# A change to a kernel

A Trainium2 kernel in Tile for eight cores. Each change is traced through the code before it is run; then its result is given, and at the end why.

## The inputs

The reference program's inputs, by name, type and shape, before any split over the cores:

~~~text
L0_attn_x: bfloat16 [2, 512, 512]
L0_attn_in_proj_w: bfloat16 [18560, 512]
L0_attn_conv_w: bfloat16 [10240, 1, 4]
L0_attn_conv_b: bfloat16 [10240]
L0_attn_dt_bias: bfloat16 [128]
L0_attn_A_log: bfloat16 [128]
L0_attn_D: bfloat16 [128]
L0_attn_norm_w: bfloat16 [8192]
L0_attn_out_proj_w: bfloat16 [512, 8192]
L0_ffn_W: bfloat16 [512, 512]
L0_ffn_b: bfloat16 [512]
L0_ffn_A: bfloat16 [16, 16, 512]
L0_ffn_B: bfloat16 [16, 512, 16]
L0_ffn_probs: bfloat16 [16]
~~~

## The kernel

This version passes the check below.

~~~python
import numpy as np
import ml_dtypes
from concourse import mybir, bass
import concourse.tile as tile
F = mybir.ActivationFunctionType
A = mybir.AluOpType
BF = mybir.dt.bfloat16
F32 = mybir.dt.float32
SH = ("core_a", "core_b", "hbm")
EPS = 1e-5
def input_shard_spec():
    return {
        "L0_attn_dt_bias": (SH,),
        "L0_attn_A_log": (SH,),
        "L0_attn_D": (SH,),
        "L0_attn_norm_w": (SH,),
        "L0_attn_out_proj_w": (None, SH),
    }
def _consts():
    i = np.arange(128)
    ident = (i[:, None] == i[None, :])
    t1 = (i[:, None] <= i[None, :])
    t2 = (i[:, None] > i[None, :])
    ones = np.ones((128, 128))
    m = np.arange(32)
    s0 = (m[None, :] == (i % 16)[:, None])
    s1 = ((m[None, :] - 16) == (i % 16)[:, None])
    c = np.concatenate([ident, t1, t2, ones, s0, s1], axis=1).astype(np.float32)
    h = np.arange(16)
    nd = -((i[:, None] % 16) == h[None, :]).astype(np.float32) * (i[:, None] < 48)
    nd = np.repeat(nd[:, :, None], 128, axis=2).reshape(128, 2048)
    mk = np.tile(np.where(i[:, None] > i[None, :], -1e37, 0.0), (1, 4))
    c = np.concatenate([c, mk.astype(np.float32)], axis=1)
    return c.astype(ml_dtypes.bfloat16), nd.astype(ml_dtypes.bfloat16)
def kernel(tc, ins, outs):
    nc = tc.nc
    V, S, G, T, SY = nc.vector, nc.scalar, nc.gpsimd, nc.tensor, nc.sync
    out = outs[0]
    x = ins["L0_attn_x"]
    W = ins["L0_attn_in_proj_w"]
    cwd = ins["L0_attn_conv_w"]
    cbd = ins["L0_attn_conv_b"]
    pid = SY.partition_id()
    cst_np, nd_np = _consts()
    cst_d = nc.inline_tensor(cst_np, name="cst_tab")
    nd_d = nc.inline_tensor(nd_np, name="nd_tab")
    GRP = [list(range(8))]
    with tc.sbuf_pool(name="sb", bufs=1) as sb, \
            tc.sbuf_pool(name="wk", bufs=2) as wk, \
            tc.psum_pool(name="ps", bufs=1) as ps:
        recv = [sb.tile([128, 1024], BF, name=f"recv{z}") for z in range(4)]
        every_t = sb.tile([128, 8, 512], BF, name="every")
        every = [every_t[z * 32:(z + 1) * 32] for z in range(4)]
        cc_cm = tc.collective(replica_groups=GRP, shared_outs=[r[:] for r in recv] + [every_t[:]], sems=8)
        cc = cc_cm.__enter__()
        def pmm(dt=F32, shape=(128, 512), tag="mm", bufs=3):
            return ps.tile(list(shape), dt, name="p_" + tag, tag=tag, bufs=bufs)
        cst = sb.tile([128, 1088], BF, name="cst")
        SY.dma_start(out=cst[:], in_=cst_d[:, :])
        ident, t1, t2, ones = (cst[:, k * 128:(k + 1) * 128] for k in range(4))
        mask4 = cst[:, 576:1088]
        sel = [cst[:, 512:544], cst[:, 544:576]]
        def stage():
            return wk.tile([128, 4, 512], BF, name="stg", tag="stg", bufs=4)
        xts = [stage(), stage()]
        for hf in range(2):
            for b in range(2):
                q = hf * 4 + b * 2
                S.dma_start(out=xts[hf][:, b * 2:b * 2 + 2, :], in_=x[b, hf * 256:(hf + 1) * 256, :].rearrange("(a p) d -> p a d", p=128))
        wsts = {}
        w0 = stage()
        SY.dma_start(out=w0[0:16, 2, :], in_=W[bass.ds(pid * 16 + 18432, 16), :])
        SY.dma_start(out=w0[:, 0:1, :], in_=W[bass.ds(pid * 128 + 16384, 128), :].rearrange("(a p) d -> p a d", p=128))
        SY.dma_start(out=w0[:, 1:2, :], in_=W[bass.ds(pid * 128 + 17408, 128), :].rearrange("(a p) d -> p a d", p=128))
        wsts.update({8: w0[:, 0], 9: w0[:, 1], 18: w0[:, 2]})
        for j, base in ((0, 8192), (10, 0)):
            for i in range(2):
                w = stage()
                SY.dma_start(out=w[:], in_=W[bass.ds(pid * 1024 + base + i * 512, 512), :].rearrange("(a p) d -> p a d", p=128))
                wsts.update({j + i * 4 + k: w[:, k] for k in range(4)})
        cw = sb.tile([128, 10, 4], BF, name="cw")
        SY.dma_start(out=cw[:, 0:8, :], in_=cwd[bass.ds(pid * 1024, 1024), :, :].rearrange("(a p) o k -> p a (o k)", p=128))
        SY.dma_start(out=cw[:, 8:9, :], in_=cwd[bass.ds(pid * 128 + 8192, 128), :, :].rearrange("(a p) o k -> p a (o k)", p=128))
        SY.dma_start(out=cw[:, 9:10, :], in_=cwd[bass.ds(pid * 128 + 9216, 128), :, :].rearrange("(a p) o k -> p a (o k)", p=128))
        cb = sb.tile([1, 1280], BF, name="cb")
        SY.dma_start(out=cb[0:1, 0:1024], in_=cbd[bass.ds(pid * 1024, 1024)].unsqueeze(0))
        SY.dma_start(out=cb[0:1, 1024:1152], in_=cbd[bass.ds(pid * 128 + 8192, 128)].unsqueeze(0))
        SY.dma_start(out=cb[0:1, 1152:1280], in_=cbd[bass.ds(pid * 128 + 9216, 128)].unsqueeze(0))
        small = sb.tile([128, 3, 16], BF, name="small")
        S.dma_start(out=small[:, 0, :], in_=ins["L0_attn_dt_bias"][:].partition_broadcast(128))
        S.dma_start(out=small[:, 1, :], in_=ins["L0_attn_A_log"][:].partition_broadcast(128))
        S.dma_start(out=small[:, 2, :], in_=ins["L0_attn_D"][:].partition_broadcast(128))
        drhs = [sb.tile([128, 2048], BF, name=f"drhs{i}") for i in range(2)]
        for i in range(2):
            S.dma_start(out=drhs[i][:], in_=nd_d[:, :])
        osts = []
        for i in range(2):
            o = stage()
            S.dma_start(out=o[:].rearrange("p (a x) c -> p a (x c)", a=2), in_=ins["L0_attn_out_proj_w"][i * 256:(i + 1) * 256, :].rearrange("(a p) c -> p a c", p=128))
            osts.append(o[:].rearrange("p (a x) c -> p a (x c)", a=2))
        nw8 = sb.tile([8, 128], BF, name="nw8")
        S.dma_start(out=nw8[:], in_=ins["L0_attn_norm_w"][:].rearrange("(a p) -> a p", p=128))
        fw = stage()
        S.dma_start(out=fw[:], in_=ins["L0_ffn_W"][:, :].rearrange("(a p) d -> p a d", p=128))
        fA = sb.tile([128, 2, 512], BF, name="fA")
        S.dma_start(out=fA[:], in_=ins["L0_ffn_A"][:, :, :].rearrange("e r d -> (e r) d").rearrange("(a p) d -> p a d", p=128))
        fB = sb.tile([128, 4, 16, 16], BF, name="fB")
        for a in range(4):
            S.dma_start(out=fB[:, a, :, :], in_=ins["L0_ffn_B"][:, a * 128:(a + 1) * 128, :].rearrange("e p r -> p e r"))
        fbias = sb.tile([1, 512], BF, name="fbias")
        S.dma_start(out=fbias[:], in_=ins["L0_ffn_b"][:].unsqueeze(0))
        probs = sb.tile([128, 16], BF, name="probs")
        S.dma_start(out=probs[:], in_=ins["L0_ffn_probs"][:].partition_broadcast(128))
        xr = sb.tile([32, 4, 512], BF, name="xr")
        for b in range(2):
            SY.dma_start(out=xr[b * 16:(b + 1) * 16, :, :], in_=x[b, :, :].rearrange("(z q p) d -> q p z d", q=8, p=16)[bass.ds(pid, 1), :, :, :].rearrange("q p z d -> (q p) z d"))
        mhalf = sb.tile([128, 1], F32, name="mhalf")
        V.memset(mhalf[:], -0.5)
        WT = sb.tile([128, 4, 2320], BF, name="WT")
        xnT = sb.tile([128, 4, 1024], BF, name="xnT")
        def w_transpose(tiles, width):
            n = len(tiles)
            p = pmm(BF, (128, 4, n * 128), "tp", 1)
            for j, e in enumerate(tiles):
                for kt in range(4):
                    T.transpose(p[:, kt, j * 128:j * 128 + width], wsts[e][0:width, kt * 128:(kt + 1) * 128], ident[0:width, 0:width])
            c0 = tiles[0] * 128
            V.tensor_copy(WT[:, :, c0:c0 + (n - 1) * 128 + width], p[:, :, 0:(n - 1) * 128 + width])
        def layernorm(dst, src, n):
            st = wk.tile([128, 6], F32, name="st")
            V.bn_stats(st[0:n, :], src)
            mv = wk.tile([128, 2], F32, name="mv")
            V.bn_aggr(mv[0:n, :], st[0:n, :])
            rs = wk.tile([128, 1], F32, name="rs")
            G.tensor_scalar(rs[0:n, :], mv[0:n, 1:2], EPS, None, op0=A.add)
            G.tensor_tensor(rs[0:n, :], rs[0:n, :], mhalf[0:n, :], op=A.pow)
            V.tensor_scalar(dst, src, mv[0:n, 0:1], rs[0:n, 0:1], op0=A.subtract, op1=A.mult)
        for qq in range(4):
            p = pmm(BF, (128, 4, 256), "tp", 1)
            for j in range(2):
                q = qq * 2 + j
                xn = wk.tile([128, 512], BF, name="xn")
                layernorm(xn[:], xts[q // 4][:, q % 4, :], 128)
                for kt in range(4):
                    T.transpose(p[:, kt, j * 128:(j + 1) * 128], xn[:, kt * 128:(kt + 1) * 128], ident)
            S.copy(xnT[:, :, qq * 256:(qq + 1) * 256], p[:])
        w_transpose([18], 16)
        pdt = pmm(F32, (128, 8, 16), "mm")
        for q in range(8):
            for kt in range(4):
                T.matmul(pdt[:, q, :], lhsT=xnT[:, kt, q * 128:(q + 1) * 128], rhs=WT[:, kt, 2304:2320], start=(kt == 0), stop=(kt == 3))
        dt = sb.tile([128, 8, 16], F32, name="dt")
        V.tensor_tensor(dt[:], pdt[:], small[:, 0:1, :].to_broadcast([128, 8, 16]), op=A.add)
        S.activation(dt[:], dt[:], F.Softplus)
        V.tensor_scalar(dt[:], dt[:], 0.0, 100.0, op0=A.max, op1=A.min)
        dtb = sb.tile([128, 8, 16], BF, name="dtb")
        V.tensor_copy(dtb[:], dt[:])
        negA = sb.tile([128, 16], F32, name="negA")
        S.activation(negA[:], small[:, 1, :], F.Exp)
        av = sb.tile([128, 8, 16], F32, name="av")
        V.scalar_tensor_tensor(av[:], dt[:], -1.0, negA[:].unsqueeze(1).to_broadcast([128, 8, 16]), op0=A.mult, op1=A.mult)
        def split3(dst3, src):
            V.tensor_copy(dst3[0], src)
            r = wk.tile([128, 8, 16], F32, name="r3", bufs=1)
            V.tensor_tensor(r[:], src, dst3[0], op=A.subtract)
            V.tensor_copy(dst3[1], r[:])
            r2 = wk.tile([128, 8, 16], F32, name="r4", bufs=1)
            V.tensor_tensor(r2[:], r[:], dst3[1], op=A.subtract)
            V.tensor_copy(dst3[2], r2[:])
        a3 = sb.tile([128, 3, 8, 16], BF, name="a3")
        split3([a3[:, i] for i in range(3)], av[:])
        pcum = pmm(F32, (128, 3, 128), "mm")
        for j, m in enumerate((t1, t2, ones)):
            for i in range(3):
                T.matmul(pcum[:, j, :], lhsT=m, rhs=a3[:, i].rearrange("p a b -> p (a b)"), start=(i == 0), stop=(i == 2))
        eAS = sb.tile([128, 3, 8, 16], F32, name="eAS")
        S.activation(eAS[:].rearrange("p c a b -> p c (a b)"), pcum[:], F.Exp)
        eASb = sb.tile([128, 3, 8, 16], BF, name="eASb")
        V.tensor_copy(eASb[:], eAS[:])
        acum = sb.tile([128, 8, 16], F32, name="acum")
        V.tensor_copy(acum[:].rearrange("p a b -> p (a b)"), pcum[:, 0, :])
        vt = wk.tile([128, 8, 16], F32, name="vt", bufs=1)
        V.scalar_tensor_tensor(vt[:], acum[:], 4.0, acum[:], op0=A.mult, op1=A.add)
        vd = wk.tile([128, 8, 16], F32, name="vd", bufs=1)
        V.tensor_tensor(vd[:], vt[:], acum[:], op=A.subtract)
        V.tensor_tensor(acum[:], vt[:], vd[:], op=A.subtract)
        pc = sb.tile([128, 8, 128], BF, name="pc")
        V.memset(pc[:], 0.0)
        V.memset(pc[:, :, 48:51], 1.0)
        split3([pc[:, :, i * 16:(i + 1) * 16] for i in range(3)], acum[:])
        dl = sb.tile([128, 8, 128], BF, name="dl")
        p = pmm(BF, (128, 8, 128), "tp", 1)
        for q in range(8):
            T.transpose(p[:, q, :], pc[:, q, :], ident)
        V.tensor_copy(dl[:], p[:])
        def drows(q):
            for i in range(3):
                SY.dma_start(out=drhs[q % 2][48 + i:49 + i, :], in_=dl[i * 16:(i + 1) * 16, q, :])
        for e in range(0, 18, 2):
            w_transpose([e, e + 1], 128)
        diag = sb.tile([128, 10, 4, 128], BF, name="diag")
        cwf = sb.tile([128, 10, 4], F32, name="cwf")
        V.tensor_copy(cwf[:], cw[:])
        for ct in range(10):
            for k in range(4):
                V.tensor_scalar(diag[:, ct, k, :], ident, cwf[:, ct, k:k + 1], None, op0=A.mult)
        DI = sb.tile([128, 16, 128], BF, name="DI")
        Df = sb.tile([128, 16], F32, name="Df")
        V.tensor_copy(Df[:], small[:, 2, :])
        for h in range(16):
            V.tensor_scalar(DI[:, h, :], ident, Df[:, h:h + 1], None, op0=A.mult)
        pn = pmm(BF, (128, 8), "tp", 1)
        T.transpose(pn[:], nw8[:], ident[0:8, 0:8])
        nw = sb.tile([128, 8], F32, name="nw")
        V.tensor_copy(nw[:], pn[:])
        oT = sb.tile([128, 8, 512], BF, name="oT")
        for ct in range(8):
            p = pmm(BF, (128, 512), "tp", 1)
            for a in range(4):
                T.transpose(p[:, a * 128:(a + 1) * 128], osts[a // 2][:, a % 2, ct * 128:(ct + 1) * 128], ident)
            V.tensor_scalar(oT[:, ct, :], p[:], nw[:, ct:ct + 1], None, op0=A.mult)
        BT = sb.tile([128, 2, 512], BF, name="BT")
        fBs = fB
        for a in range(4):
            V.tensor_tensor(fBs[:, a], fB[:, a], probs[:].unsqueeze(2).to_broadcast([128, 16, 16]), op=A.mult)
        for kk in range(2):
            p = pmm(BF, (128, 512), "tp", 1)
            for a in range(4):
                T.transpose(p[:, a * 128:(a + 1) * 128], fBs[:, a, kk * 8:(kk + 1) * 8, :].rearrange("p e r -> p (e r)"), ident)
            V.tensor_copy(BT[:, kk, :], p[:])
        wef = sb.tile([128, 4, 512], BF, name="wef")
        for d in range(4):
            p = pmm()
            for kk in range(2):
                T.matmul(p[:], lhsT=fA[:, kk, d * 128:(d + 1) * 128], rhs=BT[:, kk, :], start=(kk == 0), stop=False)
            for a in range(4):
                T.matmul(p[:, a * 128:(a + 1) * 128], lhsT=fw[:, a, d * 128:(d + 1) * 128], rhs=ident, start=False, stop=(a == 3))
            S.copy(wef[:, d, :], p[:])
        raw = sb.tile([128, 10, 2, 516], BF, name="raw")
        for ct in range(10):
            G.memset(raw[:, ct, :, 0:3], 0.0)
        hTs, sgs = {}, {}
        St = [sb.tile([128, 1024], BF, name=f"St{b}") for b in range(2)]
        def in_proj(hf, cts):
            for ct in cts:
                p = pmm()
                for kt in range(4):
                    T.matmul(p[:], lhsT=WT[:, kt, ct * 128:(ct + 1) * 128], rhs=xnT[:, kt, hf * 512:(hf + 1) * 512], start=(kt == 0), stop=(kt == 3))
                S.copy(raw[:, ct, :, 3 + hf * 256:3 + hf * 256 + 256], p[:].rearrange("p (b t) -> p b t", b=2))
        def conv(q):
            hf, b, zz = q // 4, (q % 4) // 2, q % 2
            z = hf * 2 + zz
            hTs[q] = wk.tile([128, 1280], BF, name="hT", tag="hT", bufs=4)
            for c0, n in ((8, 2), (0, 4), (4, 4)):
                p = pmm()
                T.matmul(p[:, 0:n * 128], lhsT=ones[0:1, :], rhs=cb[0:1, c0 * 128:(c0 + n) * 128], start=True, stop=False)
                for j in range(n):
                    for k in range(4):
                        T.matmul(p[:, j * 128:(j + 1) * 128], lhsT=raw[:, c0 + j, b, z * 128 + k:z * 128 + k + 128], rhs=diag[:, c0 + j, k, :], start=False, stop=(j == n - 1 and k == 3))
                S.activation(hTs[q][:, c0 * 128:(c0 + n) * 128], p[:, 0:n * 128], F.Silu)
        def gate(q):
            sgs[q] = wk.tile([128, 1024], BF, name="sg", tag="sg", bufs=4)
            for j in range(2):
                p = pmm()
                for kt in range(4):
                    T.matmul(p[:], lhsT=xnT[:, kt, q * 128:(q + 1) * 128], rhs=WT[:, kt, 1280 + j * 512:1280 + (j + 1) * 512], start=(kt == 0), stop=(kt == 3))
                S.activation(sgs[q][:, j * 512:(j + 1) * 512], p[:], F.Silu)
        def ssd(q, part):
            hf, b, zz = q // 4, (q % 4) // 2, q % 2
            z = hf * 2 + zz
            drows(q)
            p = pmm(BF, (128, 256), "tp", 1)
            for j in range(2):
                T.transpose(p[:, j * 128:(j + 1) * 128], hTs[q][:, 1024 + j * 128:1152 + j * 128], ident)
            bcT = wk.tile([128, 256], BF, name="bcT")
            V.tensor_copy(bcT[:], p[:])
            pg = pmm(F32, (128, 128), "mm")
            T.matmul(pg[:], lhsT=bcT[:, 0:128], rhs=bcT[:, 128:256], start=True, stop=True)
            gs = wk.tile([128, 128], BF, name="gs")
            V.tensor_copy(gs[:], pg[:])
            xdt = wk.tile([128, 16, 64], BF, name="xdt")
            hv = hTs[q][:, 0:1024].rearrange("p (h d) -> p h d", d=64)
            G.tensor_tensor(xdt[:], hv, dtb[:, q, :].unsqueeze(2).to_broadcast([128, 16, 64]), op=A.mult)
            M = wk.tile([128, 16, 128], BF, name="M")
            for g4 in range(4):
                pd = pmm(F32, (128, 512), "df", 2)
                T.matmul(pd[:], lhsT=dl[:, q, :], rhs=drhs[q % 2][:, g4 * 512:(g4 + 1) * 512], start=True, stop=False)
                T.matmul(pd[:], lhsT=ident, rhs=mask4, start=False, stop=True)
                e = wk.tile([128, 4, 128], BF, name="e", bufs=2)
                S.activation(e[:].rearrange("p a b -> p (a b)"), pd[:], F.Exp)
                V.tensor_tensor(M[:, g4 * 4:(g4 + 1) * 4, :], e[:], gs[:].unsqueeze(1).to_broadcast([128, 4, 128]), op=A.mult)
            g = wk.tile([128, 1024], BF, name="g")
            for j in range(2):
                py = pmm(F32, (128, 512), "y", 2)
                if z > 0:
                    po = pmm()
                    T.matmul(po[:], lhsT=bcT[:, 128:256], rhs=St[b][:, j * 512:(j + 1) * 512], start=True, stop=True)
                    tmp = wk.tile([128, 8, 64], BF, name="tmp")
                    V.tensor_tensor(tmp[:], po[:].rearrange("p (h d) -> p h d", d=64), eAS[:, 0, q, j * 8:(j + 1) * 8].unsqueeze(2).to_broadcast([128, 8, 64]), op=A.mult)
                    T.matmul(py[:], lhsT=ident, rhs=tmp[:].rearrange("p a b -> p (a b)"), start=True, stop=False)
                for h8 in range(8):
                    h = j * 8 + h8
                    T.matmul(py[:, h8 * 64:(h8 + 1) * 64], lhsT=DI[:, h, :], rhs=hTs[q][:, h * 64:(h + 1) * 64], start=(z == 0 and h8 == 0), stop=False)
                for h8 in range(8):
                    h = j * 8 + h8
                    T.matmul(py[:, h8 * 64:(h8 + 1) * 64], lhsT=M[:, h, :], rhs=xdt[:, h, :], start=False, stop=(h8 == 7))
                V.tensor_tensor(g[:, j * 512:(j + 1) * 512], py[:], sgs[q][:, j * 512:(j + 1) * 512], op=A.mult)
            if z < 3:
                xd2 = wk.tile([128, 16, 64], BF, name="xd2")
                G.tensor_tensor(xd2[:], xdt[:], eASb[:, 1, q, :].unsqueeze(2).to_broadcast([128, 16, 64]), op=A.mult)
                if z > 0:
                    ss = wk.tile([128, 16, 64], BF, name="ss", bufs=1)
                    G.tensor_tensor(ss[:], St[b][:].rearrange("p (h d) -> p h d", d=64), eASb[:, 2, q, :].unsqueeze(2).to_broadcast([128, 16, 64]), op=A.mult)
                for j in range(2):
                    po = pmm()
                    T.matmul(po[:], lhsT=hTs[q][:, 1024:1152], rhs=xd2[:, j * 8:(j + 1) * 8, :].rearrange("p a b -> p (a b)"), start=True, stop=True)
                    if z > 0:
                        V.tensor_tensor(St[b][:, j * 512:(j + 1) * 512], po[:], ss[:, j * 8:(j + 1) * 8, :].rearrange("p a b -> p (a b)"), op=A.add)
                    else:
                        V.tensor_copy(St[b][:, j * 512:(j + 1) * 512], po[:])
            sq = wk.tile([128, 1024], BF, name="sq", bufs=1)
            ssq = wk.tile([128, 1], F32, name="ssq")
            S.activation(sq[:], g[:], F.Square, accum_out=ssq[:])
            rr = wk.tile([128, 1], F32, name="rr")
            V.tensor_scalar(rr[:], ssq[:], 1.0 / 1024, EPS, op0=A.mult, op1=A.add)
            G.tensor_tensor(rr[:], rr[:], mhalf[:], op=A.pow)
            p = pmm(BF, (128, 8, 128), "tp", 1)
            for ct in range(8):
                T.transpose(p[:, ct, :], g[:, ct * 128:(ct + 1) * 128], ident)
            gT = wk.tile([128, 8, 128], BF, name="gT", bufs=1)
            V.tensor_copy(gT[:], p[:])
            po = pmm()
            for ct in range(8):
                T.matmul(po[:], lhsT=gT[:, ct, :], rhs=oT[:, ct, :], start=(ct == 0), stop=(ct == 7))
            S.activation(part[:, b, :], po[:], F.Copy, scale=rr[:])
        def finish(z, part):
            inc = cc.remote_dma_broadcast_einops(recv[z][:], part[:].rearrange("p b f -> p (b f)"), remote_sem=cc.sems[2 * z], rearrange="R (S p) f -> S (R p) f")
            cc.wait_inc(cc.sems[2 * z], inc, acquire=[recv[z][:]])
            p1 = pmm(F32, (32, 512), "mm")
            for b in range(2):
                T.matmul(p1[:], lhsT=sel[b], rhs=recv[z][:, b * 512:(b + 1) * 512], start=(b == 0), stop=(b == 1))
            x1 = wk.tile([32, 512], F32, name="x1", bufs=1)
            V.tensor_tensor(x1[:], p1[:], xr[:, z, :], op=A.add)
            xn2 = wk.tile([32, 512], BF, name="xn2")
            layernorm(xn2[:], x1[:], 32)
            p = pmm(BF, (128, 4, 32), "tp", 1)
            for kt in range(4):
                T.transpose(p[:, kt, :], xn2[:, kt * 128:(kt + 1) * 128], ident[0:32, 0:32])
            xt2 = wk.tile([128, 4, 32], BF, name="xt2")
            V.tensor_copy(xt2[:], p[:])
            p2 = pmm(F32, (32, 512), "mm")
            T.matmul(p2[:], lhsT=ones[0:1, 0:32], rhs=fbias[:], start=True, stop=False)
            for kt in range(4):
                T.matmul(p2[:], lhsT=xt2[:, kt, :], rhs=wef[:, kt, :], start=False, stop=(kt == 3))
            ob = sb.tile([32, 512], BF, name=f"ob{z}")
            V.tensor_tensor(ob[:], p2[:], x1[:], op=A.add)
            inc = cc.remote_dma_broadcast_einops(every[z], ob[:], remote_sem=cc.sems[2 * z + 1], repeat="R p f -> S p R f")
            cc.wait_inc(cc.sems[2 * z + 1], inc, acquire=[every[z]])
            for b in range(2):
                SY.dma_start(out=out[b, z * 128:(z + 1) * 128, :].rearrange("(r p) d -> p r d", p=16), in_=every_t[z * 32 + b * 16:z * 32 + (b + 1) * 16, :, :])
        for hf in range(2):
            in_proj(hf, [8, 9] + list(range(8)))
            for q in range(hf * 4, hf * 4 + 4):
                conv(q)
                gate(q)
            for zz in range(2):
                part = wk.tile([128, 2, 512], BF, name="part")
                for b in range(2):
                    ssd(hf * 4 + b * 2 + zz, part)
                finish(hf * 2 + zz, part)
        cc_cm.__exit__(None, None, None)
~~~

## The check

Each version is built for the chip and then run in the instruction-level simulator with its race detector on. The run must end, and the outputs must be finite and agree with the reference within bounds. A version can fail by a data race, a semaphore race, a deadlock, NaN or inf, wrong values, a read of memory that it has not written, or a refusal by the build. The simulator fills memory that was never written with NaN and refuses most reads of bytes that still belong to an earlier tile. Tile gives a tile its slot at its first write; tiles of one tag take their slots in the order in which the code first writes them, while other ready work may be reordered; a deadlock over slots is found when the kernel is built.

## Change 1, to the kernel above

~~~diff
--- before.py
+++ after.py
@@ -6,6 +6,7 @@
 A = mybir.AluOpType
 BF = mybir.dt.bfloat16
 F32 = mybir.dt.float32
+F16 = mybir.dt.float16
 SH = ("core_a", "core_b", "hbm")
 EPS = 1e-5
 def input_shard_spec():
@@ -25,13 +26,9 @@
     m = np.arange(32)
     s0 = (m[None, :] == (i % 16)[:, None])
     s1 = ((m[None, :] - 16) == (i % 16)[:, None])
-    c = np.concatenate([ident, t1, t2, ones, s0, s1], axis=1).astype(np.float32)
-    h = np.arange(16)
-    nd = -((i[:, None] % 16) == h[None, :]).astype(np.float32) * (i[:, None] < 48)
-    nd = np.repeat(nd[:, :, None], 128, axis=2).reshape(128, 2048)
-    mk = np.tile(np.where(i[:, None] > i[None, :], -1e37, 0.0), (1, 4))
-    c = np.concatenate([c, mk.astype(np.float32)], axis=1)
-    return c.astype(ml_dtypes.bfloat16), nd.astype(ml_dtypes.bfloat16)
+    tap = (np.arange(63)[None, :] == (i % 63)[:, None]) & (i < 126)[:, None]
+    c = np.concatenate([ident, t1, t2, ones, s0, s1, tap], axis=1).astype(np.float32)
+    return c.astype(ml_dtypes.bfloat16)
 def kernel(tc, ins, outs):
     nc = tc.nc
     V, S, G, T, SY = nc.vector, nc.scalar, nc.gpsimd, nc.tensor, nc.sync
@@ -41,12 +38,11 @@
     cwd = ins["L0_attn_conv_w"]
     cbd = ins["L0_attn_conv_b"]
     pid = SY.partition_id()
-    cst_np, nd_np = _consts()
-    cst_d = nc.inline_tensor(cst_np, name="cst_tab")
-    nd_d = nc.inline_tensor(nd_np, name="nd_tab")
+    cst_d = nc.inline_tensor(_consts(), name="cst_tab")
     GRP = [list(range(8))]
     with tc.sbuf_pool(name="sb", bufs=1) as sb, \
             tc.sbuf_pool(name="wk", bufs=2) as wk, \
+            tc.tile_pool(name="dr", bufs=1, space=bass.MemoryType.DRAM) as dr, \
             tc.psum_pool(name="ps", bufs=1) as ps:
         recv = [sb.tile([128, 1024], BF, name=f"recv{z}") for z in range(4)]
         every_t = sb.tile([128, 8, 512], BF, name="every")
@@ -55,13 +51,13 @@
         cc = cc_cm.__enter__()
         def pmm(dt=F32, shape=(128, 512), tag="mm", bufs=3):
             return ps.tile(list(shape), dt, name="p_" + tag, tag=tag, bufs=bufs)
-        cst = sb.tile([128, 1088], BF, name="cst")
-        SY.dma_start(out=cst[:], in_=cst_d[:, :])
+        cst = sb.tile([128, 640], BF, name="cst")
+        S.dma_start(out=cst[:, 0:639], in_=cst_d[:, :])
         ident, t1, t2, ones = (cst[:, k * 128:(k + 1) * 128] for k in range(4))
-        mask4 = cst[:, 576:1088]
         sel = [cst[:, 512:544], cst[:, 544:576]]
+        tapm = cst[:, 576:639]
         def stage():
-            return wk.tile([128, 4, 512], BF, name="stg", tag="stg", bufs=4)
+            return wk.tile([128, 4, 512], BF, name="stg", tag="stg", bufs=7)
         xts = [stage(), stage()]
         for hf in range(2):
             for b in range(2):
@@ -78,21 +74,33 @@
                 w = stage()
                 SY.dma_start(out=w[:], in_=W[bass.ds(pid * 1024 + base + i * 512, 512), :].rearrange("(a p) d -> p a d", p=128))
                 wsts.update({j + i * 4 + k: w[:, k] for k in range(4)})
-        cw = sb.tile([128, 10, 4], BF, name="cw")
-        SY.dma_start(out=cw[:, 0:8, :], in_=cwd[bass.ds(pid * 1024, 1024), :, :].rearrange("(a p) o k -> p a (o k)", p=128))
-        SY.dma_start(out=cw[:, 8:9, :], in_=cwd[bass.ds(pid * 128 + 8192, 128), :, :].rearrange("(a p) o k -> p a (o k)", p=128))
-        SY.dma_start(out=cw[:, 9:10, :], in_=cwd[bass.ds(pid * 128 + 9216, 128), :, :].rearrange("(a p) o k -> p a (o k)", p=128))
-        cb = sb.tile([1, 1280], BF, name="cb")
-        SY.dma_start(out=cb[0:1, 0:1024], in_=cbd[bass.ds(pid * 1024, 1024)].unsqueeze(0))
-        SY.dma_start(out=cb[0:1, 1024:1152], in_=cbd[bass.ds(pid * 128 + 8192, 128)].unsqueeze(0))
-        SY.dma_start(out=cb[0:1, 1152:1280], in_=cbd[bass.ds(pid * 128 + 9216, 128)].unsqueeze(0))
+        cwf_d = dr.tile([1281, 4], BF, name="cwf_d")
+        SY.dma_start(out=cwf_d[0:1024, :], in_=cwd[bass.ds(pid * 1024, 1024), :, :].rearrange("c o k -> c (o k)"))
+        SY.dma_start(out=cwf_d[1024:1152, :], in_=cwd[bass.ds(pid * 128 + 8192, 128), :, :].rearrange("c o k -> c (o k)"))
+        SY.dma_start(out=cwf_d[1152:1280, :], in_=cwd[bass.ds(pid * 128 + 9216, 128), :, :].rearrange("c o k -> c (o k)"))
+        Wd = sb.tile([128, 2, 21, 63], BF, name="Wd")
+        cwr = sb.tile([128, 21, 4], BF, name="cwr")
+        G.memset(cwr[:], 0.0)
+        for sh in range(2):
+            SY.dma_start(out=cwr[sh * 63:sh * 63 + 63, 0:20, 0:3], in_=cwf_d[0:1260, sh:sh + 3].rearrange("(g c) k -> c g k", c=63))
+            SY.dma_start(out=cwr[sh * 63:sh * 63 + 20, 20, 0:3], in_=cwf_d[1260:1280, sh:sh + 3])
+        for pr in range(2):
+            V.tensor_tensor(Wd[:, pr], tapm.unsqueeze(1).to_broadcast([128, 21, 63]), cwr[:, :, 2 * pr:2 * pr + 1].to_broadcast([128, 21, 63]), op=A.mult)
+        wdf = Wd[126:127, 0].rearrange("p g c -> p (g c)")
+        SY.dma_start(out=wdf[:, 0:1024], in_=cbd[bass.ds(pid * 1024, 1024)].unsqueeze(0))
+        SY.dma_start(out=wdf[:, 1024:1152], in_=cbd[bass.ds(pid * 128 + 8192, 128)].unsqueeze(0))
+        SY.dma_start(out=wdf[:, 1152:1280], in_=cbd[bass.ds(pid * 128 + 9216, 128)].unsqueeze(0))
+        R2 = []
+        for b in range(2):
+            r = sb.tile([128, 21, 260], BF, name=f"R2{b}")
+            G.memset(r[:], 1.0)
+            G.memset(r[:, :, 0:3], 0.0)
+            SY.dma_start(out=r[126:127, :, 0:3], in_=cst_d[0:1, 384:447].rearrange("o (g c) -> o g c", c=3))
+            R2.append(r)
         small = sb.tile([128, 3, 16], BF, name="small")
         S.dma_start(out=small[:, 0, :], in_=ins["L0_attn_dt_bias"][:].partition_broadcast(128))
         S.dma_start(out=small[:, 1, :], in_=ins["L0_attn_A_log"][:].partition_broadcast(128))
         S.dma_start(out=small[:, 2, :], in_=ins["L0_attn_D"][:].partition_broadcast(128))
-        drhs = [sb.tile([128, 2048], BF, name=f"drhs{i}") for i in range(2)]
-        for i in range(2):
-            S.dma_start(out=drhs[i][:], in_=nd_d[:, :])
         osts = []
         for i in range(2):
             o = stage()
@@ -120,7 +128,7 @@
         xnT = sb.tile([128, 4, 1024], BF, name="xnT")
         def w_transpose(tiles, width):
             n = len(tiles)
-            p = pmm(BF, (128, 4, n * 128), "tp", 1)
+            p = pmm(BF, (128, 4, n * 128), "tp", 2)
             for j, e in enumerate(tiles):
                 for kt in range(4):
                     T.transpose(p[:, kt, j * 128:j * 128 + width], wsts[e][0:width, kt * 128:(kt + 1) * 128], ident[0:width, 0:width])
@@ -136,7 +144,7 @@
             G.tensor_tensor(rs[0:n, :], rs[0:n, :], mhalf[0:n, :], op=A.pow)
             V.tensor_scalar(dst, src, mv[0:n, 0:1], rs[0:n, 0:1], op0=A.subtract, op1=A.mult)
         for qq in range(4):
-            p = pmm(BF, (128, 4, 256), "tp", 1)
+            p = pmm(BF, (128, 4, 256), "tp", 2)
             for j in range(2):
                 q = qq * 2 + j
                 xn = wk.tile([128, 512], BF, name="xn")
@@ -159,105 +167,79 @@
         S.activation(negA[:], small[:, 1, :], F.Exp)
         av = sb.tile([128, 8, 16], F32, name="av")
         V.scalar_tensor_tensor(av[:], dt[:], -1.0, negA[:].unsqueeze(1).to_broadcast([128, 8, 16]), op0=A.mult, op1=A.mult)
-        def split3(dst3, src):
-            V.tensor_copy(dst3[0], src)
-            r = wk.tile([128, 8, 16], F32, name="r3", bufs=1)
-            V.tensor_tensor(r[:], src, dst3[0], op=A.subtract)
-            V.tensor_copy(dst3[1], r[:])
-            r2 = wk.tile([128, 8, 16], F32, name="r4", bufs=1)
-            V.tensor_tensor(r2[:], r[:], dst3[1], op=A.subtract)
-            V.tensor_copy(dst3[2], r2[:])
-        a3 = sb.tile([128, 3, 8, 16], BF, name="a3")
-        split3([a3[:, i] for i in range(3)], av[:])
+        a16 = sb.tile([128, 8, 16], F16, name="a16")
+        V.tensor_scalar(a16[:], av[:], -110.0, None, op0=A.max)
         pcum = pmm(F32, (128, 3, 128), "mm")
         for j, m in enumerate((t1, t2, ones)):
-            for i in range(3):
-                T.matmul(pcum[:, j, :], lhsT=m, rhs=a3[:, i].rearrange("p a b -> p (a b)"), start=(i == 0), stop=(i == 2))
+            T.matmul(pcum[:, j, :], lhsT=m, rhs=a16[:].rearrange("p a b -> p (a b)"), start=True, stop=True)
         eAS = sb.tile([128, 3, 8, 16], F32, name="eAS")
         S.activation(eAS[:].rearrange("p c a b -> p c (a b)"), pcum[:], F.Exp)
         eASb = sb.tile([128, 3, 8, 16], BF, name="eASb")
         V.tensor_copy(eASb[:], eAS[:])
-        acum = sb.tile([128, 8, 16], F32, name="acum")
-        V.tensor_copy(acum[:].rearrange("p a b -> p (a b)"), pcum[:, 0, :])
-        vt = wk.tile([128, 8, 16], F32, name="vt", bufs=1)
-        V.scalar_tensor_tensor(vt[:], acum[:], 4.0, acum[:], op0=A.mult, op1=A.add)
-        vd = wk.tile([128, 8, 16], F32, name="vd", bufs=1)
-        V.tensor_tensor(vd[:], vt[:], acum[:], op=A.subtract)
-        V.tensor_tensor(acum[:], vt[:], vd[:], op=A.subtract)
-        pc = sb.tile([128, 8, 128], BF, name="pc")
-        V.memset(pc[:], 0.0)
-        V.memset(pc[:, :, 48:51], 1.0)
-        split3([pc[:, :, i * 16:(i + 1) * 16] for i in range(3)], acum[:])
-        dl = sb.tile([128, 8, 128], BF, name="dl")
-        p = pmm(BF, (128, 8, 128), "tp", 1)
-        for q in range(8):
-            T.transpose(p[:, q, :], pc[:, q, :], ident)
-        V.tensor_copy(dl[:], p[:])
-        def drows(q):
-            for i in range(3):
-                SY.dma_start(out=drhs[q % 2][48 + i:49 + i, :], in_=dl[i * 16:(i + 1) * 16, q, :])
-        for e in range(0, 18, 2):
-            w_transpose([e, e + 1], 128)
-        diag = sb.tile([128, 10, 4, 128], BF, name="diag")
-        cwf = sb.tile([128, 10, 4], F32, name="cwf")
-        V.tensor_copy(cwf[:], cw[:])
-        for ct in range(10):
-            for k in range(4):
-                V.tensor_scalar(diag[:, ct, k, :], ident, cwf[:, ct, k:k + 1], None, op0=A.mult)
+        raw_d = dr.tile([1280, 2, 512], BF, name="raw_d")
+        hTs, sgs, bcTs, gss, xdts, xd2s, Ms, gs_, rrs = ({} for _ in range(9))
         DI = sb.tile([128, 16, 128], BF, name="DI")
         Df = sb.tile([128, 16], F32, name="Df")
         V.tensor_copy(Df[:], small[:, 2, :])
         for h in range(16):
             V.tensor_scalar(DI[:, h, :], ident, Df[:, h:h + 1], None, op0=A.mult)
-        pn = pmm(BF, (128, 8), "tp", 1)
-        T.transpose(pn[:], nw8[:], ident[0:8, 0:8])
         nw = sb.tile([128, 8], F32, name="nw")
-        V.tensor_copy(nw[:], pn[:])
         oT = sb.tile([128, 8, 512], BF, name="oT")
-        for ct in range(8):
-            p = pmm(BF, (128, 512), "tp", 1)
+        wef = sb.tile([128, 4, 512], BF, name="wef")
+        def prep_out():
+            pn = pmm(BF, (128, 8), "tp", 2)
+            T.transpose(pn[:], nw8[:], ident[0:8, 0:8])
+            V.tensor_copy(nw[:], pn[:])
+            for ct in range(8):
+                p = pmm(BF, (128, 512), "tp", 2)
+                for a in range(4):
+                    T.transpose(p[:, a * 128:(a + 1) * 128], osts[a // 2][:, a % 2, ct * 128:(ct + 1) * 128], ident)
+                V.tensor_scalar(oT[:, ct, :], p[:], nw[:, ct:ct + 1], None, op0=A.mult)
+        def prep_ffn():
+            BT = sb.tile([128, 2, 512], BF, name="BT")
+            fBs = fB
             for a in range(4):
-                T.transpose(p[:, a * 128:(a + 1) * 128], osts[a // 2][:, a % 2, ct * 128:(ct + 1) * 128], ident)
-            V.tensor_scalar(oT[:, ct, :], p[:], nw[:, ct:ct + 1], None, op0=A.mult)
-        BT = sb.tile([128, 2, 512], BF, name="BT")
-        fBs = fB
-        for a in range(4):
-            V.tensor_tensor(fBs[:, a], fB[:, a], probs[:].unsqueeze(2).to_broadcast([128, 16, 16]), op=A.mult)
-        for kk in range(2):
-            p = pmm(BF, (128, 512), "tp", 1)
-            for a in range(4):
-                T.transpose(p[:, a * 128:(a + 1) * 128], fBs[:, a, kk * 8:(kk + 1) * 8, :].rearrange("p e r -> p (e r)"), ident)
-            V.tensor_copy(BT[:, kk, :], p[:])
-        wef = sb.tile([128, 4, 512], BF, name="wef")
-        for d in range(4):
-            p = pmm()
+                V.tensor_tensor(fBs[:, a], fB[:, a], probs[:].unsqueeze(2).to_broadcast([128, 16, 16]), op=A.mult)
             for kk in range(2):
-                T.matmul(p[:], lhsT=fA[:, kk, d * 128:(d + 1) * 128], rhs=BT[:, kk, :], start=(kk == 0), stop=False)
-            for a in range(4):
-                T.matmul(p[:, a * 128:(a + 1) * 128], lhsT=fw[:, a, d * 128:(d + 1) * 128], rhs=ident, start=False, stop=(a == 3))
-            S.copy(wef[:, d, :], p[:])
-        raw = sb.tile([128, 10, 2, 516], BF, name="raw")
-        for ct in range(10):
-            G.memset(raw[:, ct, :, 0:3], 0.0)
-        hTs, sgs = {}, {}
+                p = pmm(BF, (128, 512), "tp", 2)
+                for a in range(4):
+                    T.transpose(p[:, a * 128:(a + 1) * 128], fBs[:, a, kk * 8:(kk + 1) * 8, :].rearrange("p e r -> p (e r)"), ident)
+                V.tensor_copy(BT[:, kk, :], p[:])
+            for d in range(4):
+                p = pmm()
+                for kk in range(2):
+                    T.matmul(p[:], lhsT=fA[:, kk, d * 128:(d + 1) * 128], rhs=BT[:, kk, :], start=(kk == 0), stop=False)
+                for a in range(4):
+                    T.matmul(p[:, a * 128:(a + 1) * 128], lhsT=fw[:, a, d * 128:(d + 1) * 128], rhs=ident, start=False, stop=(a == 3))
+                S.copy(wef[:, d, :], p[:])
         St = [sb.tile([128, 1024], BF, name=f"St{b}") for b in range(2)]
         def in_proj(hf, cts):
             for ct in cts:
                 p = pmm()
                 for kt in range(4):
                     T.matmul(p[:], lhsT=WT[:, kt, ct * 128:(ct + 1) * 128], rhs=xnT[:, kt, hf * 512:(hf + 1) * 512], start=(kt == 0), stop=(kt == 3))
-                S.copy(raw[:, ct, :, 3 + hf * 256:3 + hf * 256 + 256], p[:].rearrange("p (b t) -> p b t", b=2))
+                rw = wk.tile([128, 512], BF, name="rw", bufs=4)
+                S.copy(rw[:], p[:])
+                SY.dma_start(out=raw_d[ct * 128:(ct + 1) * 128, :, hf * 256:(hf + 1) * 256], in_=rw[:].rearrange("p (b t) -> p b t", b=2))
+        def load_taps(hf):
+            for b in range(2):
+                for sh in range(2):
+                    c0 = 3 - sh if hf == 0 else 0
+                    t0 = 0 if hf == 0 else 253 + sh
+                    n = 258 - c0
+                    SY.dma_start(out=R2[b][sh * 63:sh * 63 + 63, 0:20, c0:258], in_=raw_d[0:1260, b, t0:t0 + n].rearrange("(g c) t -> c g t", c=63))
+                    SY.dma_start(out=R2[b][sh * 63:sh * 63 + 20, 20, c0:258], in_=raw_d[1260:1280, b, t0:t0 + n])
         def conv(q):
             hf, b, zz = q // 4, (q % 4) // 2, q % 2
             z = hf * 2 + zz
             hTs[q] = wk.tile([128, 1280], BF, name="hT", tag="hT", bufs=4)
-            for c0, n in ((8, 2), (0, 4), (4, 4)):
-                p = pmm()
-                T.matmul(p[:, 0:n * 128], lhsT=ones[0:1, :], rhs=cb[0:1, c0 * 128:(c0 + n) * 128], start=True, stop=False)
+            for g0, n in ((16, 5), (0, 8), (8, 8)):
+                p = pmm(F32, (128, 512), "mm")
                 for j in range(n):
-                    for k in range(4):
-                        T.matmul(p[:, j * 128:(j + 1) * 128], lhsT=raw[:, c0 + j, b, z * 128 + k:z * 128 + k + 128], rhs=diag[:, c0 + j, k, :], start=False, stop=(j == n - 1 and k == 3))
-                S.activation(hTs[q][:, c0 * 128:(c0 + n) * 128], p[:, 0:n * 128], F.Silu)
+                    for pr in range(2):
+                        T.matmul(p[:, j * 63:(j + 1) * 63], lhsT=R2[b][0:127, g0 + j, zz * 128 + 2 * pr:zz * 128 + 2 * pr + 128], rhs=Wd[0:127, pr, g0 + j, :], start=(pr == 0 and j == 0), stop=(j == n - 1 and pr == 1))
+                w = min(1280, (g0 + n) * 63) - g0 * 63
+                S.activation(hTs[q][:, g0 * 63:g0 * 63 + w], p[:, 0:w], F.Silu)
         def gate(q):
             sgs[q] = wk.tile([128, 1024], BF, name="sg", tag="sg", bufs=4)
             for j in range(2):
@@ -265,31 +247,41 @@
                 for kt in range(4):
                     T.matmul(p[:], lhsT=xnT[:, kt, q * 128:(q + 1) * 128], rhs=WT[:, kt, 1280 + j * 512:1280 + (j + 1) * 512], start=(kt == 0), stop=(kt == 3))
                 S.activation(sgs[q][:, j * 512:(j + 1) * 512], p[:], F.Silu)
-        def ssd(q, part):
-            hf, b, zz = q // 4, (q % 4) // 2, q % 2
-            z = hf * 2 + zz
-            drows(q)
-            p = pmm(BF, (128, 256), "tp", 1)
+        def qz(q):
+            return q // 4, (q % 4) // 2, (q // 4) * 2 + q % 2
+        def bcast_rhs(q):
+            ar = wk.tile([128, 16, 128], F16, name="ar", tag="stg", bufs=7)
+            G.affine_select(out=ar[:], in_=a16[:, q, :].unsqueeze(2).to_broadcast([128, 16, 128]), pattern=[[0, 16], [1, 128]], compare_op=A.is_ge, fill=0.0, base=0, channel_multiplier=-1)
+            return ar
+        def ssd_pre(q):
+            hf, b, z = qz(q)
+            ar = bcast_rhs(q)
+            p = pmm(BF, (128, 256), "tp", 2)
             for j in range(2):
                 T.transpose(p[:, j * 128:(j + 1) * 128], hTs[q][:, 1024 + j * 128:1152 + j * 128], ident)
-            bcT = wk.tile([128, 256], BF, name="bcT")
+            bcTs[q] = bcT = wk.tile([128, 256], BF, name="bcT")
             V.tensor_copy(bcT[:], p[:])
             pg = pmm(F32, (128, 128), "mm")
             T.matmul(pg[:], lhsT=bcT[:, 0:128], rhs=bcT[:, 128:256], start=True, stop=True)
             gs = wk.tile([128, 128], BF, name="gs")
-            V.tensor_copy(gs[:], pg[:])
-            xdt = wk.tile([128, 16, 64], BF, name="xdt")
+            V.tensor_tensor(gs[:], pg[:], t1, op=A.mult)
+            xdts[q] = xdt = wk.tile([128, 16, 64], BF, name="xdt", bufs=3)
             hv = hTs[q][:, 0:1024].rearrange("p (h d) -> p h d", d=64)
             G.tensor_tensor(xdt[:], hv, dtb[:, q, :].unsqueeze(2).to_broadcast([128, 16, 64]), op=A.mult)
-            M = wk.tile([128, 16, 128], BF, name="M")
+            Ms[q] = M = wk.tile([128, 16, 128], BF, name="M", tag="stg", bufs=7)
             for g4 in range(4):
-                pd = pmm(F32, (128, 512), "df", 2)
-                T.matmul(pd[:], lhsT=dl[:, q, :], rhs=drhs[q % 2][:, g4 * 512:(g4 + 1) * 512], start=True, stop=False)
-                T.matmul(pd[:], lhsT=ident, rhs=mask4, start=False, stop=True)
+                pd = pmm(F32, (128, 512), "df", 1)
+                T.matmul(pd[:], lhsT=t2, rhs=ar[:, g4 * 4:(g4 + 1) * 4, :].rearrange("p a b -> p (a b)"), start=True, stop=True)
                 e = wk.tile([128, 4, 128], BF, name="e", bufs=2)
                 S.activation(e[:].rearrange("p a b -> p (a b)"), pd[:], F.Exp)
                 V.tensor_tensor(M[:, g4 * 4:(g4 + 1) * 4, :], e[:], gs[:].unsqueeze(1).to_broadcast([128, 4, 128]), op=A.mult)
-            g = wk.tile([128, 1024], BF, name="g")
+            if z < 3:
+                xd2s[q] = xd2 = wk.tile([128, 16, 64], BF, name="xd2")
+                G.tensor_tensor(xd2[:], xdt[:], eASb[:, 1, q, :].unsqueeze(2).to_broadcast([128, 16, 64]), op=A.mult)
+        def ssd_y(q):
+            hf, b, z = qz(q)
+            bcT, M, xdt = bcTs[q], Ms[q], xdts[q]
+            gs_[q] = g = wk.tile([128, 1024], BF, name="g")
             for j in range(2):
                 py = pmm(F32, (128, 512), "y", 2)
                 if z > 0:
@@ -297,17 +289,17 @@
                     T.matmul(po[:], lhsT=bcT[:, 128:256], rhs=St[b][:, j * 512:(j + 1) * 512], start=True, stop=True)
                     tmp = wk.tile([128, 8, 64], BF, name="tmp")
                     V.tensor_tensor(tmp[:], po[:].rearrange("p (h d) -> p h d", d=64), eAS[:, 0, q, j * 8:(j + 1) * 8].unsqueeze(2).to_broadcast([128, 8, 64]), op=A.mult)
-                    T.matmul(py[:], lhsT=ident, rhs=tmp[:].rearrange("p a b -> p (a b)"), start=True, stop=False)
                 for h8 in range(8):
                     h = j * 8 + h8
-                    T.matmul(py[:, h8 * 64:(h8 + 1) * 64], lhsT=DI[:, h, :], rhs=hTs[q][:, h * 64:(h + 1) * 64], start=(z == 0 and h8 == 0), stop=False)
+                    T.matmul(py[:, h8 * 64:(h8 + 1) * 64], lhsT=DI[:, h, :], rhs=hTs[q][:, h * 64:(h + 1) * 64], start=(h8 == 0), stop=False)
                 for h8 in range(8):
                     h = j * 8 + h8
-                    T.matmul(py[:, h8 * 64:(h8 + 1) * 64], lhsT=M[:, h, :], rhs=xdt[:, h, :], start=False, stop=(h8 == 7))
+                    T.matmul(py[:, h8 * 64:(h8 + 1) * 64], lhsT=M[:, h, :], rhs=xdt[:, h, :], start=False, stop=(h8 == 7 and z == 0))
+                if z > 0:
+                    T.matmul(py[:], lhsT=ident, rhs=tmp[:].rearrange("p a b -> p (a b)"), start=False, stop=True)
                 V.tensor_tensor(g[:, j * 512:(j + 1) * 512], py[:], sgs[q][:, j * 512:(j + 1) * 512], op=A.mult)
             if z < 3:
-                xd2 = wk.tile([128, 16, 64], BF, name="xd2")
-                G.tensor_tensor(xd2[:], xdt[:], eASb[:, 1, q, :].unsqueeze(2).to_broadcast([128, 16, 64]), op=A.mult)
+                xd2 = xd2s[q]
                 if z > 0:
                     ss = wk.tile([128, 16, 64], BF, name="ss", bufs=1)
                     G.tensor_tensor(ss[:], St[b][:].rearrange("p (h d) -> p h d", d=64), eASb[:, 2, q, :].unsqueeze(2).to_broadcast([128, 16, 64]), op=A.mult)
@@ -321,18 +313,21 @@
             sq = wk.tile([128, 1024], BF, name="sq", bufs=1)
             ssq = wk.tile([128, 1], F32, name="ssq")
             S.activation(sq[:], g[:], F.Square, accum_out=ssq[:])
-            rr = wk.tile([128, 1], F32, name="rr")
+            rrs[q] = rr = wk.tile([128, 1], F32, name="rr")
             V.tensor_scalar(rr[:], ssq[:], 1.0 / 1024, EPS, op0=A.mult, op1=A.add)
             G.tensor_tensor(rr[:], rr[:], mhalf[:], op=A.pow)
-            p = pmm(BF, (128, 8, 128), "tp", 1)
+        def ssd_out(q, part):
+            hf, b, z = qz(q)
+            g = gs_[q]
+            p = pmm(BF, (128, 8, 128), "tp", 2)
             for ct in range(8):
                 T.transpose(p[:, ct, :], g[:, ct * 128:(ct + 1) * 128], ident)
-            gT = wk.tile([128, 8, 128], BF, name="gT", bufs=1)
+            gT = wk.tile([128, 8, 128], BF, name="gT", bufs=2)
             V.tensor_copy(gT[:], p[:])
             po = pmm()
             for ct in range(8):
                 T.matmul(po[:], lhsT=gT[:, ct, :], rhs=oT[:, ct, :], start=(ct == 0), stop=(ct == 7))
-            S.activation(part[:, b, :], po[:], F.Copy, scale=rr[:])
+            S.activation(part[:, b, :], po[:], F.Copy, scale=rrs[q][:])
         def finish(z, part):
             inc = cc.remote_dma_broadcast_einops(recv[z][:], part[:].rearrange("p b f -> p (b f)"), remote_sem=cc.sems[2 * z], rearrange="R (S p) f -> S (R p) f")
             cc.wait_inc(cc.sems[2 * z], inc, acquire=[recv[z][:]])
@@ -343,7 +338,7 @@
             V.tensor_tensor(x1[:], p1[:], xr[:, z, :], op=A.add)
             xn2 = wk.tile([32, 512], BF, name="xn2")
             layernorm(xn2[:], x1[:], 32)
-            p = pmm(BF, (128, 4, 32), "tp", 1)
+            p = pmm(BF, (128, 4, 32), "tp", 2)
             for kt in range(4):
                 T.transpose(p[:, kt, :], xn2[:, kt * 128:(kt + 1) * 128], ident[0:32, 0:32])
             xt2 = wk.tile([128, 4, 32], BF, name="xt2")
@@ -358,14 +353,37 @@
             cc.wait_inc(cc.sems[2 * z + 1], inc, acquire=[every[z]])
             for b in range(2):
                 SY.dma_start(out=out[b, z * 128:(z + 1) * 128, :].rearrange("(r p) d -> p r d", p=16), in_=every_t[z * 32 + b * 16:z * 32 + (b + 1) * 16, :, :])
-        for hf in range(2):
-            in_proj(hf, [8, 9] + list(range(8)))
-            for q in range(hf * 4, hf * 4 + 4):
+        order = [0, 2, 1, 3, 4, 6, 5, 7]
+        for e in (8, 0, 2, 4, 6):
+            w_transpose([e, e + 1], 128)
+            in_proj(0, [e, e + 1])
+        load_taps(0)
+        for e in range(10, 18, 2):
+            w_transpose([e, e + 1], 128)
+        for q in order[:4]:
+            gate(q)
+        prep_out()
+        parts = {}
+        for i, q in enumerate(order):
+            if i == 0:
                 conv(q)
-                gate(q)
-            for zz in range(2):
-                part = wk.tile([128, 2, 512], BF, name="part")
-                for b in range(2):
-                    ssd(hf * 4 + b * 2 + zz, part)
-                finish(hf * 2 + zz, part)
+                ssd_pre(q)
+            if i == 1:
+                in_proj(1, [8, 9] + list(range(8)))
+                load_taps(1)
+            if i == 3:
+                prep_ffn()
+            if i + 1 < 8:
+                n = order[i + 1]
+                conv(n)
+                if i + 1 >= 4:
+                    gate(n)
+                ssd_pre(n)
+            ssd_y(q)
+            z = q // 4 * 2 + q % 2
+            if i % 2 == 0:
+                parts[z] = wk.tile([128, 2, 512], BF, name="part")
+            ssd_out(q, parts[z])
+            if i % 2 == 1:
+                finish(z, parts[z])
         cc_cm.__exit__(None, None, None)
~~~

### Trace

1. Hunks in order.
 - `_consts` drops `nd` and `mk` and adds `tap`, 63 columns.
 - A DRAM pool `dr` is added; `cst` shrinks to 640 columns with 639 loaded; tag "stg" goes from 4 to 7 slots.
 - `cw`, `cb` and `diag` give way to `cwf_d`, `cwr`, `Wd` and one `R2{b}` per batch.
 - `drhs`, `split3`, `pc`, `dl` and `drows` go; `a16` (fp16) comes in.
 - PSUM "tp" goes to 2 and "df" to 1.
 - `raw` becomes DRAM tile `raw_d`; `load_taps(hf)` fills `R2`.
 - `conv` uses 63-channel groups; `ssd` is split into `ssd_pre`, `ssd_y` and `ssd_out`.
 - The main loop follows `order = [0, 2, 1, 3, 4, 6, 5, 7]`.

2. PSUM space: mm 3 + tp 2 + df 1 + y 2 = 8 tiles. The largest, `(128, 4, 256)` in bf16, is 2048 bytes, one bank, so exactly 8 banks are used. This fits.

3. Constants: 512 + 64 + 63 = 639 columns, matching `cst[:, 0:639]`. Column 639 is read by nothing, since `tapm = cst[:, 576:639]`. The ones occupy 384:512, so `cst_d[0:1, 384:447]` is 63 ones = 21 x 3, the shape of `r[126:127, :, 0:3]`.

4. Are all bytes of `Wd` and `R2` written before `conv` reads partitions 0:127? `cwr` is zeroed in full, then filled. With sh=0, elements 0..2 hold k=0..2; with sh=1 they hold k=1..3. `cwr[:, :, 2 * pr:2 * pr + 1]` gives k = 2*pr + sh. `tap` is zero on row 126, so the product writes zeros there, and the bias DMA then fills `Wd[126, 0]` for 1280 of 1323 columns. `R2` is memset to 1.0 in full. In group 20 only 20 channels are loaded; the remaining rows are finite and meet zero weights. Rows 0:1280 of `cwf_d` are written and row 1280 is not read. Every operand is initialised.

5. Tap alignment. In `load_taps(0)`, column c0 = 3 - sh holds time 0, so column c holds time c - 3 + sh. `conv` reads column zz*128 + 2*pr + i, which is time t - 3 + (2*pr + sh) = t - 3 + k. For hf=0 and sh=1, n=256, ending at time 256, all written by `in_proj(0, ...)`. For hf=1, column c holds time 253 + sh + c, which for t = 256 + zz*128 + i is again t - 3 + k; the end is 254 + 258 = 512, in bounds. The arithmetic is right provided that `R2` holds the half to which q belongs.

6. Conv accumulation: `start=(pr == 0 and j == 0)` clears the bank's bits once. By the Trainium skill's PSUM page, a later matmul without the flag overwrites where the bit is clear and adds where it is set. So columns j*63 get an overwrite at pr=0 and an add at pr=1. Widths: g0=16 gives 1280 - 1008 = 272; g0=0 and g0=8 give 504 each; all 1280 columns of `hT` are written. The reordered `py` group also starts once at h8==0 and adds `tmp` last, which agrees.

7. The decay. `ar[i, h, t]` keeps a[i] where t - i >= 0, and `t2` selects i > k, so `pd[k, t]` is the sum over k < i <= t. For t < k it is 0, exp gives 1, and `gs` is masked by `t1`. No infinity appears. `a16` is clamped at -110 and fits fp16; fp16 and bf16 operands are both 2-byte. `G.affine_select` reads and writes SBUF only.

8. Do the "stg" slots lock? The first writes are xts 2, w0, four w, then osts 2, fw, then `ar` and `M` per q. `osts` are last read in `prep_out`, before the first `ar`. `fw` stays until `prep_ffn` at i==3, leaving six slots. `ar(q)` is released in `ssd_pre(q)` and `M(q)` after `ssd_y(q)`; at most two q's are open. `hT` and `sg` have 4 slots, and the fifth user, q=4 at i=3, waits only on `ssd_y(0)`. `bcT` with 2 slots: q=1 waits on `ssd_pre(0)`, traced earlier. No cycle is found.

9. Now the loop against `R2`. There is one `R2` tile per b, with no half in its index: `r = sb.tile([128, 21, 260], BF, name=f"R2{b}")`. Before the loop, `load_taps(0)` fills both.
 - i=0: `conv(0)`, then n = order[1] = 2, `conv(2)`. Both read hf=0 data, zz=0. Correct.
 - i=1: first `in_proj(1, [8, 9] + list(range(8)))` and `load_taps(1)`, which writes `R2[b][..., 0:258]` with times 253 + sh onwards. Then n = order[2] = 1 and `conv(1)`.

10. Which half does q=1 need? `hf, b, zz = q // 4, (q % 4) // 2, q % 2` gives hf=0, b=0, zz=1, so times 128..255. It reads `R2[0]` columns 128..257, which now hold times 381 + sh onwards. Does another copy keep the first half? `conv` reads only `R2[b]`, and no reload follows. Could scheduling put `conv(1)` ahead of the load? No: the read is traced after the write, so it depends on that write. At i=2, n = order[3] = 3, again hf=0 with zz=1 and b=1, with the same fault. From i=3, n=4, 6, 5, 7 are hf=1 and correct.

11. Consequence: `hTs[1]` and `hTs[3]` are the conv outputs of times 384..511, finite and fully initialised. They meet `dtb`, `eAS` and `sgs` of q=1 and q=3. Output rows 128..255 of both batches are wrong, and `St[b]` takes the wrong update, which carries into z=2 and z=3. This is ordered by dependencies, so it is no race.

12. Remaining places. The `raw_d` round trip through DRAM is write then read of a tile, ordered by tracked dependencies and waits. `finish` keeps its semaphores 2z and 2z+1. z runs 0, 1, 2, 3 as `order` pairs b=0 and b=1 per z. `parts[z]` is created at even i. Nothing here fails earlier.

13. Weighing: the certain fault on every schedule is `load_taps(1)` at i == 1 ahead of `conv(1)` and `conv(3)`. The values stay finite and memory is defined, so the forecast is a run that ends with outputs off the reference from row 128 on. A build refusal over an unprinted rule for mixed fp16 and bf16 matmuls is a lesser possibility.

Verdict before the run: it gives wrong values (chance of passing: 3 in 100).

### Result

The version read memory that it had not written, or went out of bounds.

~~~text
concourse.bass_interp.WorkerFailure: Worker process crashed during simulation: 1 (exit code 1), 2 (exit code 1), 3 (exit code 1), 4 (exit code 1), 5 (exit code 1), 6 (exit code 1), 7 (exit code 1), 8 (exit code 1)
Worker 1 raised RuntimeError: Attempt to read data for sbuf tensor wef_382 (id: 79) accessed memory that's uninitialized
(The other workers' errors are in this exception's `raised`, and on stderr.)
~~~

## Trying a fix

Every worker is reported crashed; worker 1's line names `wef_382`, a read of uninitialised SBUF. `wef` is written only by `S.copy(wef[:, d, :], p[:])` in `prep_ffn`, which the change calls at `i == 3`. With `order = [0, 2, 1, 3, ...]`, batch 1 of z=0 is q=2, so `finish(0, ...)` is already traced at i=1, and its `p2` matmuls read `wef[:, kt, :]`. A read traced before the write gets no dependency on it. The repair must trace `prep_ffn` before the first `finish`; `i == 1` does so and keeps it out of the preamble. Step 10 found the same kind of misplacement with `load_taps(1)`: it replaces the first half in `R2` before `conv(1)` and `conv(3)`. It belongs at `i == 3`, after `conv(3)` and before `conv(4)`.

~~~diff
--- before.py
+++ after.py
@@ -371,7 +371,7 @@
             if i == 1:
                 in_proj(1, [8, 9] + list(range(8)))
+                prep_ffn()
+            if i == 3:
                 load_taps(1)
-            if i == 3:
-                prep_ffn()
             if i + 1 < 8:
                 n = order[i + 1]
~~~

All four slices of `wef` are written before `finish(0)` reads them, and `R2` changes halves only after q=0, 2, 1, 3 have read it. No tile or bank is added; `fw` gives up its "stg" slot earlier, so the slot order should hold. `load_taps(1)` still follows `in_proj(1, ...)`. The remaining risks are the precision of the fp16 decay and a later fault that the early stop hid; both look smaller than the chance of agreement. Chance of passing: 85 in 100.

The patched version passed the check.

The run confirms both moves together: `wef` is written before its first reader, and the outputs agree, so the fp16 decay holds within the bounds on the check's inputs. Neither move was run alone, and the patched version was not run on a chip. The patch cures the fault and keeps the change's structure. It gives up having the second-half taps loaded two trips ahead, and places `prep_ffn` two trips earlier; the printed code shows no other place to mend.

## Why change 1 failed

The rule comes from the stated check and the run: a read needs an earlier write in the code's order, and dependency tracking cannot supply a producer that the code issues later. Before the change, the `wef` loop stood ahead of every `finish`.

The taps follow a companion rule: a buffer that is refilled in place must have served every reader of its old contents before the refill is issued. Before the change `raw` held both halves in separate columns, so no refill took place.

A chip would be harmed too: by the code, the `p2` product for z=0 would use whatever bytes lay in that SBUF space, spoiling rows 0..127 of both batches (not run).

The trace in hindsight. Step 12 went wrong. It checked the semaphores of `finish` and the order of z, then closed with "Nothing here fails earlier", without asking who had written each operand. Step 8 had even written that `fw` stays until `prep_ffn` at i==3, but used that only to count slots. Step 13's "memory is defined" was therefore assumed, and it is false, as is its forecast of a run that ends; step 4 had established it only for `Wd`, `R2` and the taps. Setting `if i == 3: prep_ffn()` beside `if i % 2 == 1: finish(z, parts[z])` shows the early read.

The fault of steps 9 to 11 stands in the code, but the run stopped before any output was compared, so its wrong values were not run on their own. The patched version lacks it: `load_taps(1)` now follows all four convs of the first half.

To carry over. When setup code is moved into a function called on a later trip of an unrolled loop, find the first trip that reads each tile it writes and check that the call comes before it. A certain wrong-value fault found elsewhere does not end that check.
